# Tail of the edge loop: early one-hots for the last two groups, reordered closing work on three engines, and the closing sums moved into both branches of the misfit test

A Trainium2 kernel in raw Bass, reviewed for correctness before it was run.

## The reference

~~~python
import numpy as np
import jax
import jax.numpy as jnp
def _softmax(x, axis=-1):
    return jax.nn.softmax(x, axis=axis)
def _gelu(x):
    return jax.nn.gelu(x, approximate=True)
def _silu(x):
    return jax.nn.silu(x)
def _sigmoid(x):
    return jax.nn.sigmoid(x)
def _layernorm(x, axis=-1, eps=1e-05):
    m = jnp.mean(x, axis=axis, keepdims=True)
    v = jnp.var(x, axis=axis, keepdims=True)
    return (x - m) / jnp.sqrt(v + eps)
def _scatter_add(tgt, idx, src, axis=0):
    return tgt.at[idx].add(src)
def _segment_sum(src, seg, n):
    return jax.ops.segment_sum(src, seg, n)
kernel_name = 'mk_gnn_preln_d1_gnn_r8_afa90a'
def setup_inputs(seed: int=0):
    np.random.seed(seed)
    _w = jnp.asarray
    def _rec_inputs():
        import jax
        import jax.numpy as jnp
        _gk = jax.random.key(seed)
        x = -0.0005121 + 1.001 * jax.random.normal(jax.random.fold_in(_gk, 1), (6250, 64), jnp.float32)
        _s = jax.random.randint(jax.random.fold_in(_gk, 2), (100000,), 0, 6250, jnp.int32)
        _d = jax.random.randint(jax.random.fold_in(_gk, 3), (100000,), 0, 6250, jnp.int32)
        _loop = jnp.arange(6250, dtype=jnp.int32)
        src = jnp.concatenate([_s, _d, _loop])
        dst = jnp.concatenate([_d, _s, _loop])
        _o = jnp.argsort(dst, stable=True)
        src = src[_o]
        dst = dst[_o]
        edge_attr_32 = -9.77346e-05 + 0.999888 * jax.random.normal(jax.random.fold_in(_gk, 12), (206250, 32), jnp.float32)
        return (x, src, dst, edge_attr_32)
    x, src, dst, edge_attr_32 = _rec_inputs()
    def _L0_gnn_setup():
        import jax, jax.numpy as jnp
        import numpy as np
        N_NODES = 6250
        N_EDGES = 200000
        NODE_DIM = 64
        EDGE_DIM = 32
        UNITS = 64
        def _glorot(key, shape):
            fan_in, fan_out = (shape[0], shape[1])
            lim = jnp.sqrt(6.0 / (fan_in + fan_out))
            return jax.random.uniform(key, shape, jnp.float32, -lim, lim)
        key = jax.random.key(seed)
        ks = jax.random.split(key, 16)
        msg_in = 2 * NODE_DIM + EDGE_DIM
        upd_in = NODE_DIM + UNITS
        return {'node_features': jax.random.normal(ks[0], (N_NODES, NODE_DIM), jnp.float32), 'edge_features': jax.random.normal(ks[1], (N_EDGES, EDGE_DIM), jnp.float32), 'senders': jax.random.randint(ks[2], (N_EDGES,), 0, N_NODES, jnp.int32), 'receivers': jnp.sort(jax.random.randint(ks[3], (N_EDGES,), 0, N_NODES, jnp.int32)), 'W1': _glorot(ks[4], (msg_in, UNITS)), 'b1': jnp.zeros((UNITS,), jnp.float32), 'W2': _glorot(ks[5], (UNITS, UNITS)), 'b2': jnp.zeros((UNITS,), jnp.float32), 'Wa1': _glorot(ks[6], (msg_in, UNITS)), 'ba1': jnp.zeros((UNITS,), jnp.float32), 'Wa2': _glorot(ks[7], (UNITS, 1)), 'ba2': jnp.zeros((1,), jnp.float32), 'Wu1': _glorot(ks[8], (upd_in, UNITS)), 'bu1': jnp.zeros((UNITS,), jnp.float32), 'Wu2': _glorot(ks[9], (UNITS, UNITS)), 'bu2': jnp.zeros((UNITS,), jnp.float32)}
    _L0_gnn_all = _L0_gnn_setup()
    _L0_gnn_in = {k: v for k, v in _L0_gnn_all.items() if k in ('W1', 'b1', 'W2', 'b2', 'Wa1', 'ba1', 'Wa2', 'ba2', 'Wu1', 'bu1', 'Wu2', 'bu2')}
    del _L0_gnn_all
    return {'x': x, 'src': src, 'dst': dst, 'edge_attr_32': edge_attr_32, 'L0_gnn_W1': _L0_gnn_in['W1'], 'L0_gnn_b1': _L0_gnn_in['b1'], 'L0_gnn_W2': _L0_gnn_in['W2'], 'L0_gnn_b2': _L0_gnn_in['b2'], 'L0_gnn_Wa1': _L0_gnn_in['Wa1'], 'L0_gnn_ba1': _L0_gnn_in['ba1'], 'L0_gnn_Wa2': _L0_gnn_in['Wa2'], 'L0_gnn_ba2': _L0_gnn_in['ba2'], 'L0_gnn_Wu1': _L0_gnn_in['Wu1'], 'L0_gnn_bu1': _L0_gnn_in['bu1'], 'L0_gnn_Wu2': _L0_gnn_in['Wu2'], 'L0_gnn_bu2': _L0_gnn_in['bu2']}
def reference(x, src, dst, edge_attr_32, L0_gnn_W1, L0_gnn_b1, L0_gnn_W2, L0_gnn_b2, L0_gnn_Wa1, L0_gnn_ba1, L0_gnn_Wa2, L0_gnn_ba2, L0_gnn_Wu1, L0_gnn_bu1, L0_gnn_Wu2, L0_gnn_bu2):
    import jax
    import jax.numpy as jnp
    def _L0_gnn_ref(node_features, edge_features, senders, receivers, W1, b1, W2, b2, Wa1, ba1, Wa2, ba2, Wu1, bu1, Wu2, bu2):
        import jax, jax.numpy as jnp
        import numpy as np
        N_NODES = 6250
        N_EDGES = 200000
        NODE_DIM = 64
        EDGE_DIM = 32
        UNITS = 64
        def _glorot(key, shape):
            fan_in, fan_out = (shape[0], shape[1])
            lim = jnp.sqrt(6.0 / (fan_in + fan_out))
            return jax.random.uniform(key, shape, jnp.float32, -lim, lim)
        act = jax.nn.swish
        msg_in = jnp.concatenate([node_features[senders], node_features[receivers], edge_features], axis=-1)
        messages = act(msg_in @ W1 + b1) @ W2 + b2
        att_logits = act(msg_in @ Wa1 + ba1) @ Wa2 + ba2
        att = jax.nn.softmax(att_logits, axis=0)
        messages = messages * att
        aggregated = jax.ops.segment_sum(messages, receivers, num_segments=node_features.shape[0])
        upd_in = jnp.concatenate([node_features, aggregated], axis=-1)
        return act(upd_in @ Wu1 + bu1) @ Wu2 + bu2
    h = jnp.maximum(_layernorm(x, axis=-1), 0.0)
    x = x + _L0_gnn_ref(h, edge_attr_32, src, dst, L0_gnn_W1, L0_gnn_b1, L0_gnn_W2, L0_gnn_b2, L0_gnn_Wa1, L0_gnn_ba1, L0_gnn_Wa2, L0_gnn_ba2, L0_gnn_Wu1, L0_gnn_bu1, L0_gnn_Wu2, L0_gnn_bu2)
    return x
_drawn_inputs = setup_inputs
def setup_inputs(seed=0):
    import zlib
    import numpy as np
    out = dict(_drawn_inputs(seed))
    spreads = {'L0_gnn_b1': (0.0, 2.0),
     'L0_gnn_b2': (0.0, 2.0),
     'L0_gnn_ba1': (0.0, 0.8),
     'L0_gnn_bu1': (0.0, 0.1),
     'L0_gnn_bu2': (0.0, 0.1)}
    factors = {'edge_attr_32': 8.0,
     'L0_gnn_W1': 8.0,
     'L0_gnn_W2': 8.0,
     'L0_gnn_Wa1': 8.0,
     'L0_gnn_Wa2': 8.0}
    for name, (base, spread) in spreads.items():
        noise = np.random.default_rng([zlib.crc32(name.encode()), seed]).standard_normal(out[name].shape)
        drawn = base * np.exp(spread * noise) if base else spread * noise
        out[name] = jnp.asarray(drawn.astype(out[name].dtype))
    for name, factor in factors.items():
        out[name] = (out[name] * factor).astype(out[name].dtype)
    return out
~~~

## The kernel before

This version passed the check below.

Parts that the change does not touch are left out, as marked.

~~~python
import concourse.bass as bass
from concourse import mybir
from contextlib import ExitStack
N_EDGES = 206250
EDGE_TILES = 20
F32 = mybir.dt.float32
I32 = mybir.dt.int32
ALU = mybir.AluOpType
ACT = mybir.ActivationFunctionType
AX = mybir.AxisListType
def build(nc, x, src, dst, dst_row, efT, W1, b1, W2, b2, Wa1, ba1, Wa2, ba2, Wu1, bu1, Wu2, bu2, out):
    N, D = x.shape
    DE, C = efT.shape
    U = W2.shape[0]
    E = N_EDGES
    P = 128
    H2 = 2 * U
    U1 = U + 1
    TG = EDGE_TILES
    GE = TG * P
    NG = -(-C // GE)
    LAST = NG - 1
    TQ = 4
    NQ = TG // TQ
    TL = (C - LAST * GE) // P
    DUP = C - E
    WIN = P - DE
    NT = -(-N // P)
    NP = NT * P
    LT = N - (NT - 1) * P
    NBT = 4
    NB = NT // NBT
    NPAIR = (NT + 1) // 2
    UT = 8
    UB = NT // UT
    RING = 6
    ACT_ODD = 6
# ... lines 38 to 40 left out
    PIECES = [(0, 4 * NBT), (4 * NBT, 8 * NBT), (8 * NBT, NT)]
    EPS = 1e-5
    LOW = -3.0e38
    p_tab = nc.dram_tensor("p_tab", (N, H2), F32).ap()
    q_tab = nc.dram_tensor("q_tab", (N, H2), F32).ap()
    ctx = ExitStack()
    with ctx:
        def sb(name, shape, dt=F32):
            return ctx.enter_context(nc.sbuf_tensor(name, shape, dt))
        def sem(name):
            return ctx.enter_context(nc.semaphore(name))
# ... lines 52 to 89 left out
        src_all = sb("src_all", [P, C // P], I32)
        src_i = sb("src_i", [P, TG], I32)
        dst_g = sb("dst_g", [P, TG], I32)
        dst_b = sb("dst_b", [WIN, TG * P], I32)
        rel = sb("rel", [P, C // P])
        rel_g = sb("rel_g", [P, 2, TG])
        q_win = sb("q_win", [P, 2, H2])
        p_rows = sb("p_rows", [P, 2, TG * H2])
        hot = sb("hot", [P, TG * WIN])
        comb = sb("comb", [P, 2, TG * P])
        s2 = sb("s2", [P, 2, TG, 2 * U1])
        prod = sb("prod", [P, 3 * TQ, U])
        lg = sb("lg", [P, TG])
        lgb = sb("lgb", [P, 4 * TG])
        qmax = sb("qmax", [32, 1])
        qmaxB = sb("qmaxB", [32, 32])
        top = sb("top", [32, 1])
        pmax = sb("pmax", [P, 1])
        gmax = sb("gmax", [1, 1])
# ... lines 109 to 123 left out
        bank = [ctx.enter_context(nc.psum_tensor(f"bank{i}", [P, 512], F32)) for i in range(8)]
# ... lines 125 to 142 left out
        (base_ok, baseB_done, baseB_ok, var_ok, hn_ok, hT_done, h_ok, p_done, p_act, p_dve, q_done, q_ok) = (
            sem(n) for n in ("base_ok", "baseB_done", "baseB_ok", "var_ok", "hn_ok", "hT_done", "h_ok",
                             "p_done", "p_act", "p_dve", "q_done", "q_ok"))
        row_st = [sem(f"row_st{i}") for i in range(RING)]
        ef_ld = [sem("ef_ld0"), sem("ef_ld1")]
        src_ld = [sem("src_ld0"), sem("src_ld1")]
        dst_ld, dst_b_ld = sem("dst_ld"), sem("dst_b_ld")
        win_ld = [sem("win_ld0"), sem("win_ld1")]
        gath = [[sem(f"gath{a}{q}") for q in range(NQ)] for a in range(2)]
        (row_ok, rel_ok, hot_ok, abs_ok, comb_ok) = (sem(n) for n in ("row_ok", "rel_ok", "hot_ok", "abs_ok", "comb_ok"))
        tile_ok = sem("tile_ok")
        (z_done, z_ok, silu_ok, s_ok, lg_ok, qmax_ok, qmaxB_ok, top_ok, negm_ok) = (
            sem(n) for n in ("z_done", "z_ok", "silu_ok", "s_ok", "lg_ok", "qmax_ok", "qmaxB_ok", "top_ok", "negm_ok"))
        (w_ok, wm_ok, v_ok, part_done, acc_ok, ref_ok) = (
            sem(n) for n in ("w_ok", "wm_ok", "v_ok", "part_done", "acc_ok", "ref_ok"))
        (bad_ok, misfit_ok, flag_ok) = (sem(n) for n in ("bad_ok", "misfit_ok", "flag_ok"))
        (ws_ok, zp_ok, refx_ok, scaled_ok, zall_done, zall_ok, rz_ok) = (
            sem(n) for n in ("ws_ok", "zp_ok", "refx_ok", "scaled_ok", "zall_done", "zall_ok", "rz_ok"))
        (u_done, su_ok, y_done, y_ok) = (
# ... lines 162 to 169 left out
        g_zp, g_zall, g_zsum, g_rz, g_scale = (sem("g_" + n) for n in ("zp", "zall", "zsum", "rz", "scale"))
        def wait(eng, s, n):
            if not (isinstance(n, int) and n <= 0):
                eng.wait_ge(s, n)
        def groups(eng, body):
            for g in range(NG):
                body(g, g % 2)
# ... lines 177 to 188 left out
        def rows_stored(eng, fills):
            for k in range(RING):
                eng.wait_ge(row_st[k], 16 * len(range(k, fills, RING)))
        def is_last(g):
            return isinstance(g, int) and g == LAST
        def following(g):
# ... lines 195 to 206 left out
        def load_ef(eng, g, a, s):
            T = tiles(g)
            eng.dma_start(comb[WIN:P, a, 0:T * P], efT[:, bass.ds(g * GE, T * P)]).then_inc(s, 16)
        def load_dst_b(eng, g):
            T = tiles(g)
# ... lines 212 to 216 left out
        WS = 16 * (2 * 2 + 4 + 2 + 3 + 1 + 4)
# ... lines 218 to 345 left out
        def _(act):
# ... lines 347 to 386 left out
            HALF = [(0, 2 * TQ * P), (2 * TQ * P, TG * P)]
            def one_hot_abs(g, a, k):
                c0, c1 = HALF[k][0], min(HALF[k][1], tiles(g) * P)
                if k == 0:
                    act.wait_ge(dst_b_ld, 16 * (g + 1))
                    wait(act, z_done, (g - 1) * NQ)
                nc.scalar.activation(comb[0:WIN, a, c0:c1], dst_b[:, c0:c1], ACT.Abs, bias=row_of[0:WIN, bass.ds(g, 1)]).then_inc(abs_ok, 1)
            def one_hot_relu(g, a, k):
                c0, c1 = HALF[k][0], min(HALF[k][1], tiles(g) * P)
                act.wait_ge(abs_ok, 2 * g + k + 1)
                nc.scalar.activation(comb[0:WIN, a, c0:c1], comb[0:WIN, a, c0:c1], ACT.Relu, scale=-1.0, bias=ones[0:WIN, 0:1]).then_inc(comb_ok, 1)
            act.wait_ge(row_ok, 1)
            for g in range(2):
                for k in range(2):
                    one_hot_abs(g, g, k)
                    one_hot_relu(g, g, k)
            nc.scalar.activation(ref[:], ones[0:U1, 0:1].broadcast_to([U1, NP]), ACT.Copy, scale=LOW).then_inc(low_ok, 1)
            def weights(g, a):
                act.wait_ge(negm_ok, 4 * (g + 1))
                nm = neg_max[:, bass.ds(g, 1)]
                act.sem_inc(turn, 1)
                nc.scalar.activation(ps_w[:, 0:tiles(g)], lgb[:, 0:tiles(g)], ACT.Exp, bias=nm).then_inc(w_ok, 1)
                if not (isinstance(g, int) and g == 0):
                    nc.scalar.activation(fade[:, a:a + 1], neg_max[:, bass.ds(g - 1, 1)], ACT.Exp, scale=-1.0, bias=nm).then_inc(w_ok, 1)
                else:
                    nc.scalar.activation(fade[:, a:a + 1], row_no[:], ACT.Exp).then_inc(w_ok, 1)
            def group(g, a):
                nxt2 = following(g)[1]
                if is_last(g):
                    weights(g - 1, 1 - a)
                for q in range(tiles(g) // TQ):
                    act.wait_ge(z_ok, g * NQ + q + 1)
                    nc.scalar.activation(silu_rows(a, q), halves(ps_z[q][:]), ACT.Silu).then_inc(silu_ok, 1)
                    if q == 2:
                        if g > 0 and not is_last(g):
                            weights(g - 1, 1 - a)
                        if nxt2 is not None:
                            one_hot_abs(nxt2, a, 0)
                    if q == 3 and nxt2 is not None:
                        one_hot_relu(nxt2, a, 0)
                    if q == 4 and nxt2 is not None:
                        one_hot_abs(nxt2, a, 1)
                        one_hot_relu(nxt2, a, 1)
            groups(act, group)
            nc.scalar.activation(rz[:], ones[:, 0:1], ACT.Exp)
            weights(LAST, 0)
            act.wait_ge(ref_ok, 2 * LAST + 1)
            act.wait_ge(low_ok, 3)
            for b in range(UB + 1):
                c = slice(b * UT * P, (b * UT + units(b)) * P)
                nc.scalar.activation(ref[:, c], ref[:, c], ACT.Exp, bias=last_neg[0:U1, :]).then_inc(refx_ok, 1)
            act.wait_ge(flag_ok, 1)
            misfit = act.value_load(flag[0:1, 0:1], min_val=0, max_val=1)
            with act.If(misfit == 1):
                def group_any(g):
                    for q in range(tiles(g) // TQ):
                        act.wait_ge(g_zok, g * NQ + q + 1)
                        nc.scalar.activation(silu_rows(0, q), halves(ps_z[q % 2][:]), ACT.Silu).then_inc(g_th, 1)
                    act.wait_ge(g_negm, g + 1)
                    nc.scalar.activation(ps_w[:, 0:tiles(g)], lgb[:, 0:tiles(g)], ACT.Exp, bias=neg_max[:, 1:2]).then_inc(g_w, 1)
                    nc.scalar.activation(fade[:, 0:1], neg_max[:, 0:1], ACT.Exp, scale=-1.0, bias=neg_max[:, 1:2]).then_inc(g_w, 1)
                group_any(0)
                with act.Fori(1, LAST) as g:
                    group_any(g)
                group_any(LAST)
            for b in range(UB + 1):
                n = (units(b) + 1) // 2 * P
                act.wait_ge(u_done, b + 1)
                wait(act, y_done, b - 1)
                nc.scalar.activation(su[0:rows_of(b), b % 2, 0:n], ps_u[b][0:rows_of(b), 0:n], ACT.Silu, bias=bu1c[0:rows_of(b), :]).then_inc(su_ok, 1)
        @block.tensor
        def _(pe):
# ... lines 459 to 467 left out
            def table_rows(b, w, done):
                for t in range(tiles_of(b)):
                    k, half = t // 2, slice(t % 2 * D, (t % 2 + 1) * D)
                    last = nc.tensor.matmul(ps_p[b % 2][t % 2][:, k * H2:(k + 1) * H2], hP[half, (2 * b + k) * P:(2 * b + k + 1) * P], w[half, :],
                                            start=True, stop=True)
                last.then_inc(done, 1)
            transpose_rows(0)
            for b in range(NB + 1):
                if b < NB:
                    transpose_rows(b + 1)
                pe.wait_ge(h_ok, b + 1)
                wait(pe, p_act, by_act(b - 2))
                wait(pe, p_dve, by_dve(b - 2))
                table_rows(b, w_p, p_done)
                if b == 9:
                    pe.wait_ge(base_ok, 1)
                    nc.tensor.matmul(ps_small[:, 0:NG], ones[0:1, :], base_f[:], start=True, stop=True).then_inc(baseB_done, 1)
            for b in range(NB + 1):
                if b == 0:
                    pe.wait_ge(p_act, by_act(NB))
                    pe.wait_ge(p_dve, by_dve(NB))
                wait(pe, q_ok, b - 1)
                table_rows(b, w_q, q_done)
            pe.wait_ge(w_ld2, WS)
            pe.wait_ge(baseB_ok, 1)
            nc.tensor.transpose(ps_ww[0:U, 0:U1], w2e[:], ident[0:U1, 0:U1]).then_inc(ww_done, 1)
            pe.wait_ge(ww_ok, 1)
            nc.tensor.matmul(ps_ww[0:U1, 0:U], w2T[:], wu1a[:], start=True, stop=True).then_inc(ww_done, 1)
            pe.wait_ge(ww_ok, 2)
            pe.wait_ge(q_ok, NB + 1)
            def zmm(g, a, q):
                if q == 0:
                    pe.wait_ge(ef_ld[a], per(a, g, 16))
                    pe.wait_ge(win_ld[a], per(a, g, 16))
                wait(pe, silu_ok, (g - 1) * NQ + q + 1)
                if q in (0, 2):
                    pe.wait_ge(comb_ok, 2 * g + 1 + q // 2)
                for t in range(q * TQ, (q + 1) * TQ):
                    last = nc.tensor.matmul(ps_z[q][:, (t % TQ) * H2:(t % TQ + 1) * H2], comb[:, a, t * P:(t + 1) * P], q_win[:, a, :],
                                            start=True, stop=True)
                last.then_inc(z_done, 1)
            def sums(g):
                pe.wait_ge(v_ok, g + 1)
                pe.wait_ge(hot_ok, 2 * g + 2)
                wait(pe, acc_ok, g)
                T = tiles(g)
                if g == 1:
                    pe.wait_ge(bad_ok, 1)
                    nc.tensor.transpose(ps_part[0:1, P:2 * P], bad[:, 2:3], ident[:])
                for t in range(T):
                    last = nc.tensor.matmul(ps_part[0:U1, 0:WIN], v[:, t, :], hot[:, t * WIN:(t + 1) * WIN], start=(t == 0), stop=(t == T - 1))
                last.then_inc(part_done, 1)
            def group(g, a):
                nxt = following(g)[0]
                late = not (isinstance(g, int) and g == 0)
                quarters = range(tiles(nxt) // TQ) if nxt is not None else []
                for q in [q for q in (0,) if q in quarters]:
                    zmm(nxt, 1 - a, q)
                for q in [q for q in (1, 2) if q in quarters]:
                    zmm(nxt, 1 - a, q)
                if late:
                    sums(g - 1)
                for q in [q for q in (3, 4) if q in quarters]:
                    zmm(nxt, 1 - a, q)
            def own_part(b):
                n = (units(b) + 1) // 2 * P
                wait(pe, su_ok, b - 5)
                nc.tensor.matmul(ps_u[b][0:rows_of(b), 0:n], wu1d[:, 0:rows_of(b)], hP[:, b * UT // 2 * P:b * UT // 2 * P + n], start=True, stop=False)
            def keep_busy(out, n):
                for i in range(n):
                    nc.tensor.matmul(out, wu1d[:], hP[:, 0:4 * P], start=True, stop=True)
            for q in range(NQ):
                zmm(0, 0, q)
            groups(pe, group)
            pe.wait_ge(silu_ok, (LAST - 1) * NQ + 5)
            own_part(0)
            own_part(1)
            pe.wait_ge(silu_ok, LAST * NQ + TL // TQ)
            for b in range(2, 5):
                own_part(b)
            pe.wait_ge(acc_ok, LAST)
            pe.wait_ge(v_ok, NG)
            for t in range(TL):
                if t in (0, TL // 2):
                    pe.wait_ge(hot_ok, 2 * LAST + 1 + 2 * t // TL)
                if t == TL // 2 + 2:
                    pe.wait_ge(zp_ok, 1)
                    nc.tensor.matmul(ps_zall, ones[:], zp[:], start=True, stop=True).then_inc(zall_done, 1)
                last = nc.tensor.matmul(ps_part[0:U1, 0:WIN], v[:, t, :], hot[:, t * WIN:(t + 1) * WIN], start=(t == 0), stop=(t == TL - 1))
            last.then_inc(part_done, 1)
            keep_busy(ps_u[5][:], 2)
            own_part(5)
            pe.wait_ge(flag_ok, 1)
            misfit = pe.value_load(flag[0:1, 0:1], min_val=0, max_val=1)
            with pe.If(misfit == 1):
                def group_any(g):
                    pe.wait_ge(g_ld, (g + 1) * 48)
                    T = tiles(g)
                    for q in range(T // TQ):
                        wait(pe, g_zok, g * NQ + q - 1)
                        pe.sem_inc(turn, 1)
                        for t in range(q * TQ, (q + 1) * TQ):
                            last = nc.tensor.matmul(ps_z[q % 2][:, (t % TQ) * H2:(t % TQ + 1) * H2], comb[WIN:P, 0, t * P:(t + 1) * P], q_win[WIN:P, 0, :],
                                                    start=True, stop=True)
                        last.then_inc(g_z, 1)
                    pe.wait_ge(g_pmax, g + 1)
                    nc.tensor.transpose(ps_small[0:1, 0:P], pmax[:], ident[:]).then_inc(g_maxT, 1)
                    pe.wait_ge(g_gmax, g + 1)
                    nc.tensor.matmul(ps_small[:, 0:1], ones[0:1, :], gmax[:], start=True, stop=True).then_inc(g_maxB, 1)
                    pe.wait_ge(g_v, g + 1)
                    def tile_sums(i):
                        pe.wait_ge(g_hot, i + 1)
                        for t in range(T):
                            last = nc.tensor.matmul(ps_part[0:U1, 0:P], v[:, t, :], hot_g[:, t, :], start=(t == 0), stop=(t == T - 1))
                        last.then_inc(g_part, 1)
                    pe.sem_inc(turn, 1)
                    with pe.Fori(0, NT) as i:
                        tile_sums(g * NT + i)
                group_any(0)
                with pe.Fori(1, LAST) as g:
                    group_any(g)
                group_any(LAST)
                pe.wait_ge(g_zp, 1)
                nc.tensor.matmul(ps_zall, ones[:], zp[:], start=True, stop=True).then_inc(g_zall, 1)
                own_part(2)
                own_part(3)
                own_part(5)
                pe.wait_ge(g_scale, 1)
            pe.wait_ge(scale_ok, 1)
            def aggregate(b):
                n = (units(b) + 1) // 2
                pe.wait_ge(scaled_ok, b + 1)
                for j in range(min(2, units(b))):
                    cols = acc[:, b * UT * P:(b * UT + units(b)) * P].rearrange("p (t n) -> p t n", n=P)[:, j::2, :]
                    last = nc.tensor.matmul(ps_u[b][j * U:(j + 1) * U, 0:n * P].rearrange("p (t n) -> p t n", n=P), wws[:], cols,
                                            start=False, stop=True)
                last.then_inc(u_done, 1)
            def new_rows(b):
                pe.wait_ge(su_ok, b + 1)
                wait(pe, y_ok, b - 1)
                for k in range((units(b) + 1) // 2):
                    n = D * min(2, units(b) - 2 * k)
                    last = nc.tensor.matmul(ps_y[b % 2][:, k * P:k * P + n], su[0:n, b % 2, k * P:(k + 1) * P], wu2d[0:n, 0:n], start=True, stop=True)
                last.then_inc(y_done, 1)
            for b in range(UB + 1):
                aggregate(b)
# ... lines 614 to 619 left out
        def _(dve):
# ... lines 621 to 626 left out
            def centre(h):
                ts, big = slice(*PIECES[h]), [P, PIECES[h][1] - PIECES[h][0], D]
                dve.wait_ge(x_ld[h], 32 if h == 2 else 16)
                chain(nc.vector.tensor_reduce(stat[:, 0, ts], x_sb[:, ts, :], AX.X, ALU.add))
                chain(nc.vector.tensor_scalar(stat[:, 1, ts], stat[:, 0, ts], 1.0 / D, None, ALU.mult))
                nc.vector.tensor_tensor(xc[:, ts, :], x_sb[:, ts, :], stat[:, 1, ts].unsqueeze(2).broadcast_to(big), ALU.subtract).then_inc(xc_ok, 1)
            def variance(h):
                ts = slice(*PIECES[h])
# ... lines 635 to 679 left out
            dve.wait_ge(const_ok, 4)
            nc.vector.tensor_scalar(row_of[:], ps_small[:, 0:NG], -1.0, row_no[:], ALU.mult, ALU.add).then_inc(row_ok, 1)
            nc.vector.tensor_copy(base[:], ps_small[:, 0:NG]).then_inc(baseB_ok, 1)
            dve.wait_ge(w_ld2, WS)
            for b in range(NB + 1):
# ... lines 685 to 687 left out
            CG = LAST * TG
            nc.vector.tensor_tensor(rel[:, 0:CG].rearrange("p (g t) -> p g t", t=TG), dst_i[:, 0:CG].rearrange("p (g t) -> p g t", t=TG),
                                    base[:, 0:LAST].unsqueeze(2).broadcast_to([P, LAST, TG]), ALU.subtract).then_inc(rel_ok, 1)
            nc.vector.tensor_scalar(rel[:, CG:CG + TL], dst_i[:, CG:CG + TL], base[:, LAST:NG], None, ALU.subtract).then_inc(rel_ok, 1)
            dve.wait_ge(ww_done, 1)
            nc.vector.tensor_copy(w2T[:], ps_ww[0:U, 0:U1]).then_inc(ww_ok, 1)
            chain(nc.vector.tensor_copy(wa2c, wa2[:]))
            chain(nc.vector.tensor_copy(bu2c, bu2b[:]))
            chain(nc.vector.tensor_copy(iota_c, iota[:]))
            dve.wait_ge(ww_done, 2)
            nc.vector.tensor_copy(ww[:], ps_ww[0:U1, 0:U]).then_inc(ww_ok, 1)
            nc.vector.memset(zp[:], 0.0)
            rows_stored(dve, 2 * (NB + 1))
            chain(nc.vector.memset(s2[:, :, :, U:U1], 1.0))
            def worst_fit():
                dve.wait_ge(rel_ok, 2)
                chain(nc.vector.tensor_tensor(back[:, 0:LAST], base_f[:, 0:LAST], base_f[:, 1:NG], ALU.subtract))
                chain(nc.vector.tensor_reduce(bad1[:, 0:1], back[:, 0:LAST], AX.X, ALU.max))
                chain(nc.vector.tensor_reduce(bad[:, 0:1], rel[:], AX.X, ALU.max))
                chain(nc.vector.tensor_reduce(bad[:, 1:2], rel[:], AX.X, ALU.min))
                chain(nc.vector.tensor_scalar(bad[:, 0:1], bad[:, 0:1], float(1 - WIN), None, ALU.add))
                nc.vector.scalar_tensor_tensor(bad[:, 2:3], bad[:, 1:2], -1.0, bad[:, 0:1], ALU.mult, ALU.max).then_inc(bad_ok, 1)
            def set_flag():
                dve.wait_ge(misfit_ok, 1)
                chain(nc.vector.tensor_tensor(bad1[:, 2:3], bad1[:, 1:2], bad1[:, 0:1], ALU.max))
                nc.vector.tensor_scalar(flag[:], bad1[:, 2:3], 0.0, None, ALU.is_gt).then_inc(flag_ok, 1)
            def one_hots(g, k):
                T = tiles(g)
                t0, n = k * (T // 2), T // 2
                nc.vector.tensor_tensor(hot[:, t0 * WIN:(t0 + n) * WIN].rearrange("p (t n) -> p t n", t=n),
                                        iota_c[:, 0:WIN].unsqueeze(1).broadcast_to([P, n, WIN]),
                                        rel[:, bass.ds(g * TG + t0, n)].unsqueeze(2).broadcast_to([P, n, WIN]), ALU.is_equal).then_inc(hot_ok, 1)
            def set_ref(g, node):
                nc.vector.tensor_scalar(ref[:, bass.ds(node, WIN)], ones[0:U1, 0:WIN], neg_max[0:U1, bass.ds(g, 1)], -1.0, ALU.mult, ALU.mult).then_inc(ref_ok, 1)
            def base_node(g):
                return dve.value_load(base_i[0:1, bass.ds(g, 1)], min_val=0, max_val=N - WIN)
            def add_part(g, a, node=None):
                node = base_node(g) if node is None else node
                dve.wait_ge(part_done, g + 1)
                if g == 1:
                    nc.vector.tensor_reduce(bad1[:, 1:2], ps_part[0:1, P:2 * P], AX.X, ALU.max).then_inc(misfit_ok, 1)
                    set_flag()
                win = acc[:, bass.ds(node, WIN)]
                nc.vector.scalar_tensor_tensor(win, win, fade[0:U1, a:a + 1], ps_part[0:U1, 0:WIN], ALU.mult, ALU.add).then_inc(acc_ok, 1)
                set_ref(g, node)
                nc.vector.scalar_tensor_tensor(zp[:], zp[:], fade[:, a:a + 1], wsum[:, a:a + 1], ALU.mult, ALU.add).then_inc(ref_ok, 1)
            def logits(a, q0, q1, silu_sem, silu_count, s_sem, base_count):
                t0, t1 = q0 * TQ, q1 * TQ
                att = s2[:, a, t0:t1, U1:U1 + U]
                dve.wait_ge(silu_sem, silu_count)
                wait(dve, s_sem, base_count)
                nc.vector.tensor_tensor(prod[:, 0:t1 - t0], att, wa2c.unsqueeze(1).broadcast_to([P, t1 - t0, U]), ALU.mult).then_inc(s_sem, 1)
                dve.wait_ge(s_sem, base_count + 1)
                nc.vector.tensor_reduce(lg[:, t0:t1], prod[:, 0:t1 - t0], AX.X, ALU.add).then_inc(s_sem, 1)
            def weigh(T, a, ab):
                nc.vector.tensor_reduce(wsum[:, a:a + 1], ps_w[:, 0:T], AX.X, ALU.add)
                return nc.vector.tensor_tensor(v[:, 0:T, :], s2[:, ab, 0:T, 0:U1], ps_w[:, 0:T].unsqueeze(2).broadcast_to([P, T, U1]), ALU.mult)
            def add_rows(g, a, q):
                dve.wait_ge(z_done, g * NQ + q + 1)
                dve.wait_ge(gath[a][q], per(a, g, 16 * TQ))
                n = 0
                if q == 3:
                    n = H2
                    nc.vector.tensor_tensor(ps_z[q][:, 0:n], ps_z[q][:, 0:n], p_rows[:, a, q * 512:q * 512 + n], ALU.add).then_inc(tile_ok, 1)
                nc.vector.tensor_tensor(ps_z[q][:, n:], ps_z[q][:, n:], p_rows[:, a, q * 512 + n:(q + 1) * 512], ALU.add).then_inc(z_ok, 1)
            def biased(g):
                T = tiles(g)
                dve.wait_ge(s_ok, (g + 1) * 4)
                nc.vector.tensor_scalar(lgb[:, 0:T], lg[:, 0:T], ba2c[:], None, ALU.add).then_inc(lg_ok, 1)
                for k in range(1, 4):
                    lanes = slice(32 * k, 32 * (k + 1))
                    nc.vector.tensor_scalar(lgb[0:32, k * T:(k + 1) * T], lg[lanes, 0:T], ba2c[lanes, :], None, ALU.add).then_inc(lg_ok, 1)
            def lane_max(g):
                T = tiles(g)
# ... lines 762 to 768 left out
            def running_max(g):
                dve.wait_ge(top_ok, g + 1)
                wait(dve, negm_ok, 4 * g)
                for k in range(4):
                    nm = neg_max[32 * k:32 * (k + 1), bass.ds(g, 1)]
                    if g == 0:
                        nc.vector.tensor_scalar(nm, top[:], -1.0, None, ALU.mult).then_inc(negm_ok, 1)
                    else:
                        nc.vector.scalar_tensor_tensor(nm, top[:], -1.0, neg_max[0:32, bass.ds(g - 1, 1)], ALU.mult, ALU.min).then_inc(negm_ok, 1)
            def weighted(g, a):
                T = tiles(g)
                dve.wait_ge(w_ok, 2 * g + 2)
                weigh(T, a, a).then_inc(v_ok, 1)
            def group(g, a):
                late = g > 0
                add_rows(g, a, 0)
# ... lines 785 to 800 left out
                if late:
                    one_hots(g - 1, 0)
                    one_hots(g - 1, 1)
                    weighted(g - 1, 1 - a)
                if g == LAST - 1:
                    add_rows(g, a, 3)
                    add_rows(g, a, 4)
            def last_group(g, a):
                Q = TL // TQ
                nodes = base_node(LAST - 1), base_node(LAST)
                add_rows(g, a, 0)
                logits(1 - a, 2, NQ, silu_ok, g * NQ, s_ok, g * 4 - 2)
                biased(g - 1)
                lane_max(g - 1)
                spread_max(g - 1)
                running_max(g - 1)
                add_part(g - 2, a)
                one_hots(g - 1, 0)
                one_hots(g - 1, 1)
                weighted(g - 1, 1 - a)
                add_rows(g, a, 1)
                logits(a, 0, 2, silu_ok, g * NQ + 2, s_ok, g * 4)
                add_rows(g, a, 2)
                logits(a, 2, Q, silu_ok, g * NQ + Q, s_ok, g * 4 + 2)
                biased(g)
                lane_max(g)
                return nodes
            def total_weight(zall_done, zall_ok, rz_ok, scale_ok):
                dve.wait_ge(zall_done, 1)
                nc.vector.tensor_copy(zall[:], ps_zall).then_inc(zall_ok, 1)
                dve.wait_ge(zall_ok, 1)
                nc.vector.reciprocal(rz[:], zall[:]).then_inc(rz_ok, 1)
                dve.wait_ge(rz_ok, 1)
                nc.vector.tensor_scalar(wws[:], ww[:], rz[0:U1, :], None, ALU.mult).then_inc(scale_ok, 1)
            for g in range(LAST):
                group(g, g % 2)
                if g == 0:
                    worst_fit()
                if g == 2:
                    nc.vector.tensor_tensor(x_sb[:], x_sb[:], bu2c.unsqueeze(1).broadcast_to([P, NT, D]), ALU.add).then_inc(x_ok, 1)
            node_before, node = last_group(LAST, 0)
            spread_max(LAST)
            running_max(LAST)
            dve.wait_ge(negm_ok, 4 * NG)
            nc.vector.tensor_copy(last_neg[:], neg_max[:, LAST:NG]).then_inc(low_ok, 1)
            add_part(LAST - 1, 1, node_before)
            one_hots(LAST, 0)
            dve.wait_ge(ref_ok, 2 * LAST)
            set_ref(LAST, node)
            dve.wait_ge(w_ok, 2 * NG)
            nc.vector.tensor_tensor(ps_w[:, 0:TL], ps_w[:, 0:TL], mask[:], ALU.mult).then_inc(wm_ok, 1)
            dve.wait_ge(wm_ok, 1)
            nc.vector.tensor_tensor(v[:, 0:TL, :], s2[:, 0, 0:TL, 0:U1], ps_w[:, 0:TL].unsqueeze(2).broadcast_to([P, TL, U1]), ALU.mult).then_inc(v_ok, 1)
            one_hots(LAST, 1)
            nc.vector.tensor_reduce(wsum[:, 0:1], ps_w[:, 0:TL], AX.X, ALU.add).then_inc(ws_ok, 1)
            dve.wait_ge(ws_ok, 1)
            nc.vector.scalar_tensor_tensor(zp[:], zp[:], fade[:, 0:1], wsum[:, 0:1], ALU.mult, ALU.add).then_inc(zp_ok, 1)
            total_weight(zall_done, zall_ok, rz_ok, scale_ok)
            misfit = dve.value_load(flag[0:1, 0:1], min_val=0, max_val=1)
            with dve.If(misfit == 1):
                nc.vector.memset(acc[:], 0.0).then_inc(g_acc0, 1)
                nc.vector.memset(neg_max[:, 0:1], -LOW).then_inc(g_acc0, 1)
                nc.vector.memset(zp[:], 0.0).then_inc(g_acc0, 1)
                dve.wait_ge(g_acc0, 3)
                dve.wait_ge(g_step, 1)
                def group_any(g):
                    nc.vector.memset(bad[:, 0:1], 0.0).then_inc(g_start, 1)
                    k = [0]
                    per_group = NQ + 6
                    T = tiles(g)
                    def link(ins):
                        k[0] += 1
                        ins.then_inc(g_dve, 1)
                        dve.wait_ge(g_dve, g * per_group + k[0])
                    dve.wait_ge(g_gath, g * 32 * TG + 32 * T)
                    for q in range(T // TQ):
                        dve.wait_ge(g_z, g * NQ + q + 1)
                        link(nc.vector.tensor_tensor(ps_z[q % 2][:], ps_z[q % 2][:], p_rows[:, 0, q * 512:(q + 1) * 512], ALU.add))
                        nc.vector.tensor_tensor(ps_z[q % 2][:], ps_z[q % 2][:], p_rows[:, 1, q * 512:(q + 1) * 512], ALU.add).then_inc(g_zok, 1)
                        logits(0, q, q + 1, g_th, g * NQ + q + 1, g_silu, (g * NQ + q) * 2)
                    dve.wait_ge(g_silu, (g * NQ + T // TQ) * 2)
                    link(nc.vector.tensor_scalar(lgb[:, 0:T], lg[:, 0:T], ba2c[:], None, ALU.add))
                    nc.vector.tensor_reduce(pmax[:], lgb[:, 0:T], AX.X, ALU.max).then_inc(g_pmax, 1)
                    dve.wait_ge(g_maxT, g + 1)
                    nc.vector.tensor_reduce(gmax[:], ps_small[0:1, 0:P], AX.X, ALU.max).then_inc(g_gmax, 1)
                    dve.wait_ge(g_maxB, g + 1)
                    nc.vector.scalar_tensor_tensor(neg_max[:, 1:2], ps_small[:, 0:1], -1.0, neg_max[:, 0:1], ALU.mult, ALU.min).then_inc(g_negm, 1)
                    dve.wait_ge(g_w, 2 * g + 2)
                    link(nc.vector.tensor_copy(neg_max[:, 0:1], neg_max[:, 1:2]))
# ... lines 890 to 899 left out
                    def tile_sums(i, count):
                        nc.vector.tensor_scalar(rel_g[:, 1, 0:T], rel_g[:, 0, 0:T], tile0[:, bass.ds(i, 1)], None, ALU.subtract).then_inc(g_rel, 1)
                        dve.wait_ge(g_rel, count + 1)
                        nc.vector.tensor_tensor(hot_g[:, 0:T, :], iota_c.unsqueeze(1).broadcast_to([P, T, P]),
                                                rel_g[:, 1, 0:T].unsqueeze(2).broadcast_to([P, T, P]), ALU.is_equal).then_inc(g_hot, 1)
                        dve.wait_ge(g_part, count + 1)
                        cols = acc[:, bass.ds(i * P, P)]
                        nc.vector.tensor_tensor(cols, cols, ps_part[0:U1, 0:P], ALU.add).then_inc(g_acc, 1)
                        dve.wait_ge(g_acc, count + 1)
                    dve.sem_inc(turn, 1)
# ... lines 910 to 913 left out
                    group_any(g)
                group_any(LAST)
                dve.sem_inc(g_zp, 1)
                total_weight(g_zall, g_zsum, g_rz, g_scale)
                dve.wait_ge(refx_ok, UB + 1)
                nc.vector.memset(ref[:], 1.0).then_inc(g_acc0, 1)
                nc.vector.memset(fade[:, 0:1], 1.0).then_inc(g_acc0, 1)
                nc.vector.memset(ps_part[0:U1, 0:WIN], 0.0).then_inc(g_acc0, 1)
                dve.wait_ge(g_acc0, 6)
            dve.wait_ge(part_done, NG)
            win = acc[:, bass.ds(node, WIN)]
            nc.vector.scalar_tensor_tensor(win, win, fade[0:U1, 0:1], ps_part[0:U1, 0:WIN], ALU.mult, ALU.add).then_inc(acc_ok, 1)
            dve.wait_ge(acc_ok, NG)
            def rescale(b):
                c = slice(b * UT * P, (b * UT + units(b)) * P)
                dve.wait_ge(refx_ok, b + 1)
                nc.vector.tensor_tensor(acc[:, c], acc[:, c], ref[:, c], ALU.mult).then_inc(scaled_ok, 1)
            def whole_y(b):
                n = units(b)
                dve.wait_ge(y_done, b + 1)
                wait(dve, out_st[b % 2], 8 * (b - b % 2))
                nc.vector.tensor_tensor(y[:, b % 2, 0:n, :], ps_y[b % 2][:, 0:n * D].rearrange("p (t d) -> p t d", t=n),
                                        x_sb[:, b * UT:b * UT + n, :], ALU.add).then_inc(y_ok, 1)
            dve.wait_ge(x_ok, 1)
            rescale(0)
# ... lines 939 to 943 left out
_INS = ["x"] + ["L0_gnn_" + n for n in ("W1", "b1", "W2", "b2", "Wa1", "ba1", "Wa2", "ba2", "Wu1", "bu1", "Wu2", "bu2")]
def kernel(**inputs):
# ... lines 946 to 948 left out
    P = 128
    GE = EDGE_TILES * P
# ... lines 951 to 964 left out
    for name in ["x", "src", "dst", "dst_row", "efT"] + _INS[1:]:
        a = np.ascontiguousarray(laid[name])
        arrays[name] = a
        args.append(nc.dram_tensor(name, a.shape, mybir.dt.from_np(a.dtype), kind="ExternalInput").ap())
    args.append(nc.dram_tensor("out", inputs["x"].shape, F32, kind="ExternalOutput").ap())
# ... lines 970 to 973 left out
~~~

## The change

The change shortens the end of the edge pipeline. The one-hot matrices of the last two edge groups are built early, during groups 3 to 6, into a buffer of their own. PE starts the first node-update matmuls before the second-to-last segment sum, and ACT runs one SiLU ahead of the second-to-last exponentials. The branch on `misfit` is taken earlier on PE and DVE, with the closing sums emitted inside each branch. In the general path, reuse of a `ps_z` bank now waits for ACT's SiLU count.

~~~diff
--- before.py
+++ after.py
@@ -95,8 +95,9 @@
         rel_g = sb("rel_g", [P, 2, TG])
         q_win = sb("q_win", [P, 2, H2])
         p_rows = sb("p_rows", [P, 2, TG * H2])
         hot = sb("hot", [P, TG * WIN])
+        hot_end = sb("hot_end", [P, (TG + TL) * WIN])
         comb = sb("comb", [P, 2, TG * P])
         s2 = sb("s2", [P, 2, TG, 2 * U1])
         prod = sb("prod", [P, 3 * TQ, U])
         lg = sb("lg", [P, TG])
@@ -148,9 +149,10 @@
         src_ld = [sem("src_ld0"), sem("src_ld1")]
         dst_ld, dst_b_ld = sem("dst_ld"), sem("dst_b_ld")
         win_ld = [sem("win_ld0"), sem("win_ld1")]
         gath = [[sem(f"gath{a}{q}") for q in range(NQ)] for a in range(2)]
-        (row_ok, rel_ok, hot_ok, abs_ok, comb_ok) = (sem(n) for n in ("row_ok", "rel_ok", "hot_ok", "abs_ok", "comb_ok"))
+        (row_ok, rel_ok, hot_ok, hot_end_ok, abs_ok, comb_ok) = (
+            sem(n) for n in ("row_ok", "rel_ok", "hot_ok", "hot_end_ok", "abs_ok", "comb_ok"))
         tile_ok = sem("tile_ok")
         (z_done, z_ok, silu_ok, s_ok, lg_ok, qmax_ok, qmaxB_ok, top_ok, negm_ok) = (
             sem(n) for n in ("z_done", "z_ok", "silu_ok", "s_ok", "lg_ok", "qmax_ok", "qmaxB_ok", "top_ok", "negm_ok"))
         (w_ok, wm_ok, v_ok, part_done, acc_ok, ref_ok) = (
@@ -411,13 +413,13 @@
                 else:
                     nc.scalar.activation(fade[:, a:a + 1], row_no[:], ACT.Exp).then_inc(w_ok, 1)
             def group(g, a):
                 nxt2 = following(g)[1]
-                if is_last(g):
-                    weights(g - 1, 1 - a)
                 for q in range(tiles(g) // TQ):
                     act.wait_ge(z_ok, g * NQ + q + 1)
                     nc.scalar.activation(silu_rows(a, q), halves(ps_z[q][:]), ACT.Silu).then_inc(silu_ok, 1)
+                    if q == 0 and is_last(g):
+                        weights(g - 1, 1 - a)
                     if q == 2:
                         if g > 0 and not is_last(g):
                             weights(g - 1, 1 - a)
                         if nxt2 is not None:
@@ -507,16 +509,20 @@
                                             start=True, stop=True)
                 last.then_inc(z_done, 1)
             def sums(g):
                 pe.wait_ge(v_ok, g + 1)
-                pe.wait_ge(hot_ok, 2 * g + 2)
+                if g == LAST - 1:
+                    pe.wait_ge(hot_end_ok, 2)
+                else:
+                    pe.wait_ge(hot_ok, 2 * g + 2)
                 wait(pe, acc_ok, g)
                 T = tiles(g)
                 if g == 1:
                     pe.wait_ge(bad_ok, 1)
                     nc.tensor.transpose(ps_part[0:1, P:2 * P], bad[:, 2:3], ident[:])
+                hots = hot_end if g == LAST - 1 else hot
                 for t in range(T):
-                    last = nc.tensor.matmul(ps_part[0:U1, 0:WIN], v[:, t, :], hot[:, t * WIN:(t + 1) * WIN], start=(t == 0), stop=(t == T - 1))
+                    last = nc.tensor.matmul(ps_part[0:U1, 0:WIN], v[:, t, :], hots[:, t * WIN:(t + 1) * WIN], start=(t == 0), stop=(t == T - 1))
                 last.then_inc(part_done, 1)
             def group(g, a):
                 nxt = following(g)[0]
                 late = not (isinstance(g, int) and g == 0)
@@ -537,35 +543,38 @@
                 for i in range(n):
                     nc.tensor.matmul(out, wu1d[:], hP[:, 0:4 * P], start=True, stop=True)
             for q in range(NQ):
                 zmm(0, 0, q)
-            groups(pe, group)
+            for g in range(LAST):
+                group(g, g % 2)
             pe.wait_ge(silu_ok, (LAST - 1) * NQ + 5)
+            pe.wait_ge(negm_ok, 4 * LAST)
             own_part(0)
             own_part(1)
+            group(LAST, 0)
             pe.wait_ge(silu_ok, LAST * NQ + TL // TQ)
             for b in range(2, 5):
                 own_part(b)
-            pe.wait_ge(acc_ok, LAST)
-            pe.wait_ge(v_ok, NG)
-            for t in range(TL):
-                if t in (0, TL // 2):
-                    pe.wait_ge(hot_ok, 2 * LAST + 1 + 2 * t // TL)
-                if t == TL // 2 + 2:
-                    pe.wait_ge(zp_ok, 1)
-                    nc.tensor.matmul(ps_zall, ones[:], zp[:], start=True, stop=True).then_inc(zall_done, 1)
-                last = nc.tensor.matmul(ps_part[0:U1, 0:WIN], v[:, t, :], hot[:, t * WIN:(t + 1) * WIN], start=(t == 0), stop=(t == TL - 1))
-            last.then_inc(part_done, 1)
-            keep_busy(ps_u[5][:], 2)
-            own_part(5)
+            def last_sums():
+                pe.wait_ge(acc_ok, LAST)
+                pe.wait_ge(v_ok, NG)
+                pe.wait_ge(hot_end_ok, 4)
+                for t in range(TL):
+                    if t == TL // 2 + 2:
+                        pe.wait_ge(zp_ok, 1)
+                        nc.tensor.matmul(ps_zall, ones[:], zp[:], start=True, stop=True).then_inc(zall_done, 1)
+                    last = nc.tensor.matmul(ps_part[0:U1, 0:WIN], v[:, t, :], hot_end[:, (TG + t) * WIN:(TG + t + 1) * WIN],
+                                            start=(t == 0), stop=(t == TL - 1))
+                last.then_inc(part_done, 1)
             pe.wait_ge(flag_ok, 1)
             misfit = pe.value_load(flag[0:1, 0:1], min_val=0, max_val=1)
             with pe.If(misfit == 1):
+                last_sums()
                 def group_any(g):
                     pe.wait_ge(g_ld, (g + 1) * 48)
                     T = tiles(g)
                     for q in range(T // TQ):
-                        wait(pe, g_zok, g * NQ + q - 1)
+                        wait(pe, g_th, g * NQ + q - 1)
                         pe.sem_inc(turn, 1)
                         for t in range(q * TQ, (q + 1) * TQ):
                             last = nc.tensor.matmul(ps_z[q % 2][:, (t % TQ) * H2:(t % TQ + 1) * H2], comb[WIN:P, 0, t * P:(t + 1) * P], q_win[WIN:P, 0, :],
                                                     start=True, stop=True)
@@ -592,8 +601,12 @@
                 own_part(2)
                 own_part(3)
                 own_part(5)
                 pe.wait_ge(g_scale, 1)
+            with pe.If(misfit == 0):
+                last_sums()
+                keep_busy(ps_u[5][:], 2)
+                own_part(5)
             pe.wait_ge(scale_ok, 1)
             def aggregate(b):
                 n = (units(b) + 1) // 2
                 pe.wait_ge(scaled_ok, b + 1)
@@ -716,8 +729,14 @@
                 t0, n = k * (T // 2), T // 2
                 nc.vector.tensor_tensor(hot[:, t0 * WIN:(t0 + n) * WIN].rearrange("p (t n) -> p t n", t=n),
                                         iota_c[:, 0:WIN].unsqueeze(1).broadcast_to([P, n, WIN]),
                                         rel[:, bass.ds(g * TG + t0, n)].unsqueeze(2).broadcast_to([P, n, WIN]), ALU.is_equal).then_inc(hot_ok, 1)
+            def end_hots(g, k):
+                t0, n = k * (tiles(g) // 2), tiles(g) // 2
+                c0 = ((g - LAST + 1) * TG + t0) * WIN
+                nc.vector.tensor_tensor(hot_end[:, c0:c0 + n * WIN].rearrange("p (t n) -> p t n", t=n),
+                                        iota_c[:, 0:WIN].unsqueeze(1).broadcast_to([P, n, WIN]),
+                                        rel[:, g * TG + t0:g * TG + t0 + n].unsqueeze(2).broadcast_to([P, n, WIN]), ALU.is_equal).then_inc(hot_end_ok, 1)
             def set_ref(g, node):
                 nc.vector.tensor_scalar(ref[:, bass.ds(node, WIN)], ones[0:U1, 0:WIN], neg_max[0:U1, bass.ds(g, 1)], -1.0, ALU.mult, ALU.mult).then_inc(ref_ok, 1)
             def base_node(g):
                 return dve.value_load(base_i[0:1, bass.ds(g, 1)], min_val=0, max_val=N - WIN)
@@ -806,26 +825,22 @@
                     add_rows(g, a, 3)
                     add_rows(g, a, 4)
             def last_group(g, a):
                 Q = TL // TQ
-                nodes = base_node(LAST - 1), base_node(LAST)
                 add_rows(g, a, 0)
                 logits(1 - a, 2, NQ, silu_ok, g * NQ, s_ok, g * 4 - 2)
                 biased(g - 1)
                 lane_max(g - 1)
                 spread_max(g - 1)
                 running_max(g - 1)
+                add_rows(g, a, 1)
                 add_part(g - 2, a)
-                one_hots(g - 1, 0)
-                one_hots(g - 1, 1)
                 weighted(g - 1, 1 - a)
-                add_rows(g, a, 1)
                 logits(a, 0, 2, silu_ok, g * NQ + 2, s_ok, g * 4)
                 add_rows(g, a, 2)
                 logits(a, 2, Q, silu_ok, g * NQ + Q, s_ok, g * 4 + 2)
                 biased(g)
                 lane_max(g)
-                return nodes
             def total_weight(zall_done, zall_ok, rz_ok, scale_ok):
                 dve.wait_ge(zall_done, 1)
                 nc.vector.tensor_copy(zall[:], ps_zall).then_inc(zall_ok, 1)
                 dve.wait_ge(zall_ok, 1)
@@ -837,28 +852,32 @@
                 if g == 0:
                     worst_fit()
                 if g == 2:
                     nc.vector.tensor_tensor(x_sb[:], x_sb[:], bu2c.unsqueeze(1).broadcast_to([P, NT, D]), ALU.add).then_inc(x_ok, 1)
-            node_before, node = last_group(LAST, 0)
-            spread_max(LAST)
-            running_max(LAST)
-            dve.wait_ge(negm_ok, 4 * NG)
-            nc.vector.tensor_copy(last_neg[:], neg_max[:, LAST:NG]).then_inc(low_ok, 1)
-            add_part(LAST - 1, 1, node_before)
-            one_hots(LAST, 0)
-            dve.wait_ge(ref_ok, 2 * LAST)
-            set_ref(LAST, node)
-            dve.wait_ge(w_ok, 2 * NG)
-            nc.vector.tensor_tensor(ps_w[:, 0:TL], ps_w[:, 0:TL], mask[:], ALU.mult).then_inc(wm_ok, 1)
-            dve.wait_ge(wm_ok, 1)
-            nc.vector.tensor_tensor(v[:, 0:TL, :], s2[:, 0, 0:TL, 0:U1], ps_w[:, 0:TL].unsqueeze(2).broadcast_to([P, TL, U1]), ALU.mult).then_inc(v_ok, 1)
-            one_hots(LAST, 1)
-            nc.vector.tensor_reduce(wsum[:, 0:1], ps_w[:, 0:TL], AX.X, ALU.add).then_inc(ws_ok, 1)
-            dve.wait_ge(ws_ok, 1)
-            nc.vector.scalar_tensor_tensor(zp[:], zp[:], fade[:, 0:1], wsum[:, 0:1], ALU.mult, ALU.add).then_inc(zp_ok, 1)
-            total_weight(zall_done, zall_ok, rz_ok, scale_ok)
+                if 3 <= g < 7:
+                    end_hots(LAST - 1 + (g - 3) // 2, (g - 3) % 2)
+            def last_sums():
+                last_group(LAST, 0)
+                spread_max(LAST)
+                running_max(LAST)
+                dve.wait_ge(negm_ok, 4 * NG)
+                nc.vector.tensor_copy(last_neg[:], neg_max[:, LAST:NG]).then_inc(low_ok, 1)
+                add_part(LAST - 1, 1, node_before)
+                dve.wait_ge(ref_ok, 2 * LAST)
+                set_ref(LAST, node)
+                dve.wait_ge(w_ok, 2 * NG)
+                nc.vector.tensor_tensor(ps_w[:, 0:TL], ps_w[:, 0:TL], mask[:], ALU.mult).then_inc(wm_ok, 1)
+                dve.wait_ge(wm_ok, 1)
+                nc.vector.tensor_tensor(v[:, 0:TL, :], s2[:, 0, 0:TL, 0:U1], ps_w[:, 0:TL].unsqueeze(2).broadcast_to([P, TL, U1]), ALU.mult).then_inc(v_ok, 1)
+                nc.vector.tensor_reduce(wsum[:, 0:1], ps_w[:, 0:TL], AX.X, ALU.add).then_inc(ws_ok, 1)
+                dve.wait_ge(ws_ok, 1)
+                nc.vector.scalar_tensor_tensor(zp[:], zp[:], fade[:, 0:1], wsum[:, 0:1], ALU.mult, ALU.add).then_inc(zp_ok, 1)
+                total_weight(zall_done, zall_ok, rz_ok, scale_ok)
+            dve.wait_ge(flag_ok, 1)
             misfit = dve.value_load(flag[0:1, 0:1], min_val=0, max_val=1)
+            node_before, node = base_node(LAST - 1), base_node(LAST)
             with dve.If(misfit == 1):
+                last_sums()
                 nc.vector.memset(acc[:], 0.0).then_inc(g_acc0, 1)
                 nc.vector.memset(neg_max[:, 0:1], -LOW).then_inc(g_acc0, 1)
                 nc.vector.memset(zp[:], 0.0).then_inc(g_acc0, 1)
                 dve.wait_ge(g_acc0, 3)
@@ -919,8 +938,10 @@
                 nc.vector.memset(ref[:], 1.0).then_inc(g_acc0, 1)
                 nc.vector.memset(fade[:, 0:1], 1.0).then_inc(g_acc0, 1)
                 nc.vector.memset(ps_part[0:U1, 0:WIN], 0.0).then_inc(g_acc0, 1)
                 dve.wait_ge(g_acc0, 6)
+            with dve.If(misfit == 0):
+                last_sums()
             dve.wait_ge(part_done, NG)
             win = acc[:, bass.ds(node, WIN)]
             nc.vector.scalar_tensor_tensor(win, win, fade[0:U1, 0:1], ps_part[0:U1, 0:WIN], ALU.mult, ALU.add).then_inc(acc_ok, 1)
             dve.wait_ge(acc_ok, NG)
~~~

## The check

The check is the build for the chip, then a run in the instruction-level simulator with its race detector on. The run must end, and the outputs must be finite and agree with the reference within bounds. The ways it can end:

A. it passes
B. a data race: two accesses to the same memory (SBUF, PSUM or DRAM) that nothing orders, a PSUM bank conflict among them
C. a semaphore race: a wait that different increments can meet, or an increment or clear that is not ordered with a wait and can change what the wait sees
D. deadlock or hang: instructions wait on each other for ever, whether the build finds the cycle, the simulator stops, or the run times out
E. NaN or inf turns up in an output or on the way
F. wrong values: finite, but they differ from the reference by more than the check allows
G. a read of memory that was never written or still holds another tile's data, or an access out of bounds
H. the build refuses the kernel: no space, an operand or instruction that the hardware rules do not allow, or a check of the builder such as low-precision accumulation
I. the chip stops the program with an error

## The review, before the run

Numbers used: NG = 81, LAST = 80, TG = 20, NQ = 5, WIN = 96. TL = 12, so the last group has three quarters.

**`hot_end`.** DVE writes it in trips 3 to 6: (79,0), (79,1), (80,0), (80,1). For group 79, `c0` is 0 and 10·96, with n = 10. For group 80 it is 20·96 and 26·96, with n = 6. The end is 32·96, exactly `(TG + TL) * WIN`. The `rel` columns end at 1612 = C/128. `rel` is complete, since `worst_fit` waits `rel_ok` 2 at g = 0. PE waits `hot_end_ok` 2 for group 79 and 4 for group 80. One engine makes the four increments in that order, and nothing rewrites the buffer.

**`hot` and `hot_ok`.** `one_hots` now runs for groups 0 to 78, giving 158 increments. The largest remaining visible wait is `2 * g + 2` at g = 78, which is 158.

**PE order.** `group(79)` issues the three `zmm(80, 0, q)` and `sums(78)`. PE then waits `silu_ok` 400 and `negm_ok` 320. DVE reaches 320 in `running_max(79)`, which needs `z_done` 401 and `silu_ok` 400. Both come before PE's new wait, so no cycle forms.

**PSUM under `own_part(0)` and `own_part(1)`.** The bank map is not shown. The general path overwrites `ps_z[0]` and `ps_z[1]` and then redoes `own_part(2)` and `own_part(3)`. That fits `ps_u[0]` and `ps_u[1]` being `ps_z[3]` and `ps_z[4]`. Group 80 never writes those two, and `silu_ok` 400 means ACT has read them. `own_part(2..4)` still waits 403. `own_part(5)` still follows the `zp_ok` wait, after the last visible read of `ps_w`.

**ACT order.** `silu(80, 0)` now precedes `weights(79)`. It writes `s2[:, 0]`, last read by `weighted(78)`. DVE issues that before `add_rows(80, 0, 0)`, which gives `z_ok` 401; ordinary groups rely on the same order. `z_ok` 402 comes from `add_rows(g, a, 1)`, which needs nothing from `weights(79)`.

**`v`, `ps_part`, `fade`, `acc`.**
- `add_part(78)` still precedes `weighted(79)`, so `part_done` 79 protects `v`.
- `sums(79)` waits `acc_ok` 79 before restarting `ps_part`.
- `fade[:, 0]` is rewritten only after `negm_ok` 324, past `add_part(78)`.
- `ref_ok` reaches 160 after `add_part(79)`, 161 after `set_ref(LAST, node)`.

**Two copies of the closing sums.** Exactly one copy runs on each engine. A Python-side counter such as the one `chain` may keep would break the second copy. The visible callees use explicit counts from `g`. In the edge loop and the closing sums, `chain` appears only in `worst_fit` and in `set_flag`, which needs g = 1. The hidden bodies of `lane_max` and `spread_max` probably use `qmax_ok`, `qmaxB_ok` and `top_ok`. `flag_ok` is raised at g = 1, so both engines can branch early. `node_before` and `node` are loaded outside both branches, so both copies and the later `win` can use them.

**Closing handshake.** PE `last_sums` waits `acc_ok` 80, `v_ok` 81 and `hot_end_ok` 4, then `zp_ok` at t = 8. DVE supplies all of them before it waits `zall_done`. `part_done` 81 follows.

**General path.** `wait(pe, g_th, g * NQ + q - 1)` is stricter than `g_zok`. ACT produces each `g_th` from earlier quarters, so it cannot lock. `own_part(5)` is issued there too.

**Numerics.** Operands and accumulation order are unchanged. Every group still starts and stops its own sum.

**Least trusted: space.** `hot_end` adds 32·96·4 = 12,288 bytes per partition. The Trainium skill's SBUF page leaves about 208 KiB usable. The large visible tensors already fill nearly half of that, and the remaining allocations and aliases are hidden. The wait on `rows_stored` before the `s2` memset suggests the row ring shares `s2`, so the author appears to manage space by overlap. Next in doubt is dynamic addressing from `node` emitted first inside an untaken branch. It is sound if address registers are computed anew in each branch.

Chances: A 73%, B 6%, C 2%, D 5%, E 1%, F 3%, G 2%, H 7%, I 1%.

Forecast: A.

## The result

The version passed the check. It also gave the right result on a Trainium2 chip.

## Which parts matter

Each of these was run through the same check:

- the change without its part at lines 415 to 511 (from `if is_last(g):`) of the kernel before: deadlocked ("DeadlockException: Deadlock detected! / simulate(): machine quiescent with 5 timeline(s) still parked — deadlock: /   core 0 I-13646: parked on SemWait { wait: SyncWait { sync_type: semaphore, id: 157, ant_name: Some("hot_ok"), wait_mode: sem_ge_imm, wait_value: Some(160), wait_reg: None }, receive_overhead_ns: 12 }")

## Why

**The one-hot counts, which the run decides.** `hot_ok` now comes only from `one_hots`. DVE calls it twice for each of groups 0 to 78, so the semaphore ends at 158.

In `sums`, group 79 is LAST - 1. The change sends it to `pe.wait_ge(hot_end_ok, 2)`. Every other call keeps `pe.wait_ge(hot_ok, 2 * g + 2)`, whose largest value is 158 at g = 78.

The run without the part at lines 415 to 511 puts the old wait back. It deadlocked on `hot_ok` with `wait_value: 160`, which is 2·79 + 2. The code order explains it:
- DVE's last `hot_ok` increments lie in `group(79)`.
- PE's wait for 160 lies later, in `sums(79)`.
- DVE moves on to `add_part(LAST - 1, 1, node_before)`, which waits for `part_done` 80.
- PE would signal `part_done` 80 only after that wait, and no instruction is left to raise `hot_ok` to 160.

The message prints only the `hot_ok` wait, so DVE's place is read from the code. The left-out part also covers the moved ACT `weights` call. The printed wait points at the semaphore line, and the ACT move was not run alone.

**`hot_end` itself.** `end_hots` runs in trips g = 3 to 6 for (79,0), (79,1), (80,0) and (80,1). With TL = 12 the pieces begin at tiles 0, 10, 20 and 26 and end at tile 32, which is `TG + TL`. One engine increments `hot_end_ok` in that order, so 2 means group 79 is ready and 4 means group 80 is. Nothing refills the buffer. A wait for 2 in `last_sums` would by its own count have covered group 79's halves alone, although `v_ok` 81, which PE also waits for, comes from a much later DVE instruction (not run).

**The earlier `own_part(0)` and `own_part(1)`.** PE issues `group(79)` first, and with it the three `zmm(80, 0, q)`. Only then does it reach `pe.wait_ge(negm_ok, 4 * LAST)`, which asks for 320. DVE gives 320 in `running_max(79)`, after `add_rows(80, 0, 0)` has waited for `z_done` 401.

So `z_done` 401 comes before PE's wait. Had the `negm_ok` wait stood before those products, PE would wait for DVE and DVE for PE (not run).

**DVE and ACT order.** `weighted(79)` waits for `w_ok` 160, which ACT's `weights(79)` raises. ACT now runs one Silu first, and that needs `z_ok` 401 from `add_rows(80, 0, 0)`, already issued by DVE. `add_part(78)` still precedes `weighted(79)`, so `part_done` 79 protects `v` from being overwritten while PE reads it.

**Two copies of the closing sums.** PE and DVE each run one copy of their own `last_sums`, chosen by the same `flag`, and both wait for `flag_ok`. The visible counts inside are absolute, such as `4 * NG` and `2 * LAST`. The addresses `node_before` and `node` are loaded before either branch, so the later `win` has its value either way. Loading `node` inside only the first branch would have left it unset on the other path (not run).

**The general path.** Within a group, a `ps_z` bank is now reused after `g_th`, which ACT raises when its Silu has read the bank. At q = 0 of a later group the count is one short of that bank's last Silu, and PE's earlier `g_pmax` wait covers it. The old `g_zok` said only that DVE's add had finished.

**Space.** The 12,288 bytes per partition of `hot_end` fit, since the build went through.

**Not settled.** The value of `misfit` is not printed, so the general path and its `g_th` wait may not have executed. The bank map behind `ps_u` and `ps_z` is left out. What the `negm_ok` wait protects, beyond delaying PE, is not shown.

## On a chip

A simulator pass alone leaves real timing open. Here the chip run gave the right result, but nothing shown says that the `misfit == 1` branch was taken in either run.

## The review in hindsight

The forecast was right. The step that counted most was "`one_hots` now runs for groups 0 to 78, giving 158 increments" together with "The largest remaining visible wait is `2 * g + 2` at g = 78, which is 158". The run with the old wait put back stopped at exactly 160, two above what DVE ever supplies, so that count was the one to make.

The review also placed the `z_done` 401 products ahead of PE's new `negm_ok` wait, which closes the other likely deadlock. Its least trusted place, space for `hot_end`, was settled by the build. It marked the bank map as an inference, which it remains.

## What to carry to other kernels

When work moves from a shared buffer to one of its own, recount both semaphores: the old one loses increments, so every wait that counted them must move or be lowered too. One wait left behind was enough to deadlock this kernel. Write out the last trip's wait value and the producer's final total as numbers and compare them.
